# A change to a kernel

A Trainium2 kernel in raw Bass. Each change is traced through the code before it is run; then its result is given, and at the end why.

## The inputs

From the reference program:

~~~python
kernel_name = 'mk_recurrent_d1_jaxref_r8_65c235'
~~~

The reference program's inputs, by name, type and shape:

~~~text
L0_attn_X: float32 [8, 256, 256]
L0_attn_ln_w: float32 [256]
L0_attn_ln_b: float32 [256]
L0_attn_W_in: float32 [256, 768]
L0_attn_b_in: float32 [768]
L0_attn_W_out: float32 [256, 256]
L0_attn_b_out: float32 [256]
L0_ffn_gate_weight: float32 [8, 256]
L0_ffn_gate_up_proj: float32 [8, 1024, 256]
L0_ffn_down_proj: float32 [8, 256, 512]
~~~

## The kernel

This version passes the check below. Parts that the changes do not touch are left out, as marked.

~~~python
from contextlib import ExitStack
import concourse.bass as bass
from concourse import mybir
P = 128
F32 = mybir.dt.float32
F32R = mybir.dt.float32r
I32 = mybir.dt.int32
ALU = mybir.AluOpType
ACT = mybir.ActivationFunctionType
AX_X = mybir.AxisListType.X
B, S, D = 8, 256, 256
NT = B * S // P
TPB = S // P
KD = D // P
E, TOPK = 8, 2
I = 512
KI = I // P
HALF = D // 2
# ... lines 19 to 25 stand in the diff
C_COS = C_UPPER + P
C_SIN = C_COS + TPB * QTR
C_REV = C_SIN + TPB * QTR
C_CONT = C_REV + E * NT
C_GRID = C_CONT + E * NT
C_JOB = C_GRID + E * NT
C_ROW = C_JOB + JOBS * E
C_ALL = C_ROW + 2
class Chain:
    def __init__(self, eng, sem):
        self.eng, self.sem, self.start, self.n, self.i, self.per = eng, sem, 0, 0, None, 0
    def enter(self, i, per):
        self.start, self.n, self.i, self.per = self.start + self.n, 0, i, per
    def leave(self, trips):
        assert self.n == self.per, self.n
        self.start, self.n, self.i = self.start + self.per * trips, 0, None
    def link(self, ins):
        ins.then_inc(self.sem, 1)
        self.n += 1
        at = self.start + self.n
        self.eng.wait_ge(self.sem, at if self.i is None else self.i * self.per + at)
def moe_mix_kernel(nc, x, ln_w, ln_b, w_in, b_in, w_out, b_out, w_gate, w_gu, w_dn, consts, out):
    with ExitStack() as ctx:
        def sb(name, shape, dt=F32):
            return ctx.enter_context(nc.sbuf_tensor(name, shape, dt))
        def sem(name):
# ... lines 52 to 59 stand in the diff
        bias = sb("bias", [2, 4 * D], F32R)
        ones2 = sb("ones2", [2, P], F32R)
        lnwb = sb("lnwb", [P, 2, KD])
        lnb2 = sb("lnb2", [P, KD, 2])
        cst = sb("cst", [P, C_ALL])
        ones = sb("ones", [P, P])
        ident = cst[:, C_IDENT:C_IDENT + P]
        upper = cst[:, C_UPPER:C_UPPER + P]
# ... lines 68 to 81 stand in the diff
        tmp = sb("tmp", [P, ET])
        first = sb("first", [P, ET])
        second = sb("second", [P, ET])
        both = sb("both", [P, ET])
        cum = sb("cum", [P, ET])
        before = sb("before", [P, ET])
        slot = sb("slot", [P, ET])
        rt = sb("rt", [P, 8, NT])
        wts = sb("wts", [P, 2, NT])
        slots_f = sb("slots_f", [P, 2, NT])
        slots_i = sb("slots_i", [P, 2, NT], I32)
# ... lines 93 to 167 stand in the diff
            eng.wait_ge(s, n + CREDIT)
        def start_at_credit(eng, *sems):
            for s in sems:
# ... lines 171 to 198 stand in the diff
            def store(j, u):
# ... lines 200 to 206 stand in the diff
                for u in range(2):
                    load(2 * i + u + 2, u)
                    store(2 * (i - 1) + u, u)
            load(JOBS - 1, (JOBS - 1) % 2)
            for j in range(JOBS - 5, JOBS):
                store(j, j % 2)
            def load_x(t, u, round_):
                wait(sp, s_ost[u], 16 * round_)
                sp.dma_start(xo[:, u, :], x[bass.ds(t * P, P), :]).then_inc(s_xo[u], 16)
# ... lines 216 to 223 stand in the diff
                for u in range(RING):
                    store_out(RING * i + u, u)
                for u in range(RING):
                    load_x(RING * i + u + RING, u, i + 1)
            for t in range(NT - RING, NT):
                store_out(t, t % RING)
            for u in range(RING):
# ... lines 231 to 238 stand in the diff
                for c in range(TOPK):
# ... lines 240 to 250 stand in the diff
                        rows_out, bass.IndirectOffsetOnAxis(slots_i[:, c, t:t + 1], axis=0)
# ... lines 252 to 273 stand in the diff
                act.activation(hT_h[:, w, :, :, :], bank[0][:, :], ACT.Copy).then_inc(s_hTh, 1)
            def copy_right(b, w, u):
                wait(act, s_qkv, TPB * b + u + 1)
                wait(act, s_qTp, b - 1)
                act.activation(qk[:, w, u, :, HALF:D],
                               bank[1 + u][:, :].rearrange("p (a d) -> p a d", a=2)[:, :, HALF:D],
                               ACT.Copy).then_inc(s_right, 1)
            def mix(b):
                wait(act, s_mix, b + 1)
                act.activation(amix[:, :], bank[4][:, 0:KD], ACT.Copy).then_inc(s_amix, 1)
                wait(act, s_amix, b + 1)
                wait(act, s_qTp, b + 1)
                wait(act, s_att, TPB * b)
                for u in range(TPB):
                    for k in range(KD):
                        ins = act.activation(yT_h[:, u, k, :], bank[5][:, u * D + k * P:u * D + (k + 1) * P],
                                             ACT.Copy, scale=amix[:, k:k + 1])
                ins.then_inc(s_yTh, 1)
            def norms(b, w):
                for u in range(TPB):
                    wait(act, s_rope, TPB * b + u + 1)
                    act.activation(ksq[:, u, :], qk[:, w, u, 1, :], ACT.Square,
                                   accum_out=knorm2[:, u:u + 1]).then_inc(s_act, 1)
                wait(act, s_act, TPB * (b + 1))
                wait(act, s_kv, b)
                act.activation(knorm[:, :], knorm2[:, :], ACT.Sqrt).then_inc(s_kn, 1)
            def step(b, w, ahead=2):
                if ahead >= 1:
                    copy_right(b + 1, 1 - w, 0)
                mix(b)
                if ahead >= 2:
                    copy_turned(b + 2, w)
                if ahead >= 1:
                    copy_right(b + 1, 1 - w, 1)
                    norms(b + 1, 1 - w)
            copy_turned(0, 0)
            copy_turned(1, 1)
# ... lines 311 to 350 stand in the diff
                            s_hTq, s_down)
# ... lines 352 to 383 stand in the diff
            pe.matmul(bank[6][:, 0:ET], ones[:, :], before[:, :], start=False, stop=True)
            pe.matmul(bank[6][:, ET:ET + E], ones[:, :],
                      cum[:, :].rearrange("p (e t) -> p e t", e=E)[:, :, NT - 1],
                      start=True, stop=True).then_inc(s_pos, 1)
            def products(o, left, right):
                for k in range(KD):
                    (lh, ll), (rh, rl) = left(k), right(k)
                    for a, c in ((lh, rh), (lh, rl), (ll, rh)):
                        ins = pe.matmul(o, a, c, start=False, stop=(k == KD - 1 and a is ll))
                return ins
            def turn_h(b):
                wait(pe, s_h0, b + 1)
                wait(pe, s_hTl, b)
                for u in range(TPB):
                    for k in range(KD):
                        ins = pe.transpose(bank[0][:, u * D + k * P:u * D + (k + 1) * P],
                                           h0[:, u, k * P:(k + 1) * P], ident)
                ins.then_inc(s_hTp, 1)
            def project(b, w, u):
                t = TPB * b + u
# ... lines 404 to 411 stand in the diff
                ins.then_inc(s_qkv, 1)
            def mix(b, w):
                wait(pe, s_kv, b + 1)
                wait(pe, s_amix, b)
                for k in range(KD):
                    for u in range(TPB):
                        ins = pe.matmul(bank[4][:, k:k + 1], kv[:, u, k * P:(k + 1) * P], krec[:, u:u + 1],
                                        start=(u == 0), stop=(u == TPB - 1))
                ins.then_inc(s_mix, 1)
                wait(pe, s_yTl, b)
                for u in range(TPB):
                    for k in range(KD):
                        ins = pe.transpose(bank[5][:, u * D + k * P:u * D + (k + 1) * P],
                                           qk[:, w, u, 0, k * P:(k + 1) * P], ident)
                ins.then_inc(s_qTp, 1)
            def project_out(b):
                wait(pe, s_yTl, b + 1)
                wait(pe, s_sum, TPB * b)
# ... lines 430 to 434 left out
            def step(b, w, ahead=2):
                if ahead >= 1:
                    project(b + 1, 1 - w, 0)
                mix(b, w)
                if ahead >= 2:
                    turn_h(b + 2)
                if ahead >= 1:
                    project(b + 1, 1 - w, 1)
                project_out(b)
            pe.wait_ge(s_slots, 1)
            pe.wait_ge(s_bias, 1)
            pe.wait_ge(s_wl, 1)
            turn_h(0)
# ... lines 448 to 574 stand in the diff
            top, total, rtotal, m1, m2, i1, den, rden = (rt[:, n, :] for n in range(8))
            wait(dve, s_logit, NT)
            link(dve.tensor_reduce(top, te(logits), AX_X, ALU.max))
            dve.tensor_tensor(et(tmp[:, :]), et(logits), bc(top, NT), ALU.subtract).then_inc(s_shift, 1)
            dve.wait_ge(s_exp, 1)
# ... lines 580 to 583 left out
            dve.wait_ge(s_cst, 16)
# ... lines 585 to 594 left out
            dve.tensor_tensor(before[:, :], cum[:, :], both[:, :], ALU.subtract).then_inc(s_pick, 1)
# ... lines 596 to 606 left out
            link(dve.tensor_scalar(blk_beg[:, :], blk_beg[:, :], float(P), None, ALU.mult))
            link(dve.tensor_tensor(et(slot[:, :]), et(bank[6][:, 0:ET]),
                                   blk_beg[:, :].rearrange("p (e a) -> p e a", a=1).broadcast_to([P, E, NT]), ALU.add))
            for c, pick in enumerate((first, second)):
# ... lines 611 to 624 stand in the diff
                    t = TPB * b + u
                    ins = dve.tensor_scalar(h0[:, u:u + 1, :], xn[:, bass.ds(t, 1), :], mean[:, 1, bass.ds(t, 1)],
                                            rstd[:, 1, bass.ds(t, 1)], ALU.subtract, ALU.mult)
                ins.then_inc(s_h0, 1)
            def low_turned(b, w):
                wait(dve, s_hTh, b + 1)
                dve.tensor_tensor(hT_l[:, w, :, :, :], bank[0][:, :], hT_h[:, w, :, :, :].bitcast(F32),
                                  ALU.subtract).then_inc(s_hTl, 1)
            def rotate(b, w, u):
                t = TPB * b + u
                wait(dve, s_right, t + 1)
                ab = bank[1 + u][:, :].rearrange("p (a d) -> p a d", a=2)
                for o, c in ((rc, C_COS), (rs, C_SIN)):
                    tab = cst[:, c + u * QTR:c + (u + 1) * QTR].rearrange("p (a b f) -> p a b f", a=1, b=1)
                    ins = dve.tensor_tensor(
# ... lines 640 to 642 left out
                ins.then_inc(s_rot, 1)
                wait(dve, s_rot, t + 1)
                dve.tensor_tensor(qk[:, w, u, :, 0:QTR], rc[:, u, :, 0:QTR], rs[:, u, :, QTR:HALF], ALU.subtract)
                dve.tensor_tensor(qk[:, w, u, :, QTR:HALF], rc[:, u, :, QTR:HALF], rs[:, u, :, 0:QTR],
                                  ALU.add).then_inc(s_rope, 1)
            def weigh(b, w):
                wait(dve, s_rope, TPB * (b + 1))
# ... lines 650 to 652 left out
                wait(dve, s_kn, b + 1)
                dve.reciprocal(krec[:, :], knorm[:, :]).then_inc(s_kv, 1)
            def low_mixed(b):
                wait(dve, s_yTh, b + 1)
                for u in range(TPB):
                    for k in range(KD):
                        ins = dve.scalar_tensor_tensor(
                            yT_l[:, u, k, :], bank[5][:, u * D + k * P:u * D + (k + 1) * P], amix[:, k:k + 1],
                            yT_h[:, u, k, :].bitcast(F32), ALU.mult, ALU.subtract)
                ins.then_inc(s_yTl, 1)
            def add_input(b):
                wait(dve, s_att, TPB * (b + 1))
                for u in range(TPB):
                    t = TPB * b + u
                    dve.tensor_tensor(ss[:, bass.ds(t, 1), :], bank[7][:, u * D:(u + 1) * D],
                                      xn[:, bass.ds(t, 1), :], ALU.add).then_inc(s_sum, 1)
            def step(b, w, ahead=3):
                if ahead >= 1:
                    rotate(b + 1, 1 - w, 0)
                low_mixed(b)
                if ahead >= 2:
                    low_turned(b + 2, w)
                if ahead >= 3:
                    normalise(b + 3)
                if ahead >= 1:
                    rotate(b + 1, 1 - w, 1)
                    weigh(b + 1, 1 - w)
                add_input(b)
            normalise(0)
            normalise(1)
            low_turned(0, 0)
            normalise(2)
            low_turned(1, 1)
# ... lines 686 to 733 stand in the diff
    c[:, C_IDENT:C_IDENT + P] = np.eye(P)
    c[:, C_UPPER:C_UPPER + P] = np.triu(np.ones((P, P)), 1)
    inv = (1.0 / np.float32(10000.0) ** (np.arange(0, HALF, 2, dtype=np.float32) / np.float32(HALF))).astype(np.float32)
    ang = (np.arange(S, dtype=np.float32)[:, None] * inv[None, :]).astype(np.float32)
    for at, f in ((C_COS, np.cos), (C_SIN, np.sin)):
        c[:, at:at + TPB * QTR] = f(ang).reshape(TPB, P, QTR).transpose(1, 0, 2).reshape(P, -1)
    c[:, C_REV:C_REV + E * NT] = np.repeat(E - np.arange(E), NT)
    c[:, C_CONT:C_CONT + E * NT] = np.tile((np.arange(NT) > 0), E)
    c[:, C_GRID:C_GRID + E * NT] = np.tile(P * np.arange(NT), E)
# ... lines 743 to 745 left out
def kernel(**inputs):
# ... lines 747 to 753 left out
    w_in = a["L0_attn_W_in"].reshape(D, 3, D)[:, :, perm].reshape(D, 3 * D)
# ... lines 755 to 777 left out
~~~

## The check

Each version is built for the chip and then run in the instruction-level simulator with its race detector on. The run must end, and the outputs must be finite and agree with the reference within bounds. A version can fail by a data race, a semaphore race, a deadlock, NaN or inf, wrong values, a read of memory that it has not written, or a refusal by the build. The simulator fills memory that was never written with NaN and refuses most reads of bytes that still belong to an earlier tile.

## Change 1, to the kernel above

~~~diff
--- before.py
+++ after.py
@@ -19,7 +19,9 @@
 QTR = HALF // 2
 JOBS = (TOPK * NT * P + E * (P - 1)) // P
 EPS = 1e-5
-WORK = 4608
+XCH = 4
+RW = 3
+NA = 4
 CREDIT = 16
 C_IDENT = 0
 C_UPPER = C_IDENT + P
@@ -52,8 +54,9 @@
             return ctx.enter_context(nc.semaphore(name))
         rows_in = nc.dram_tensor("rows_in", [JOBS * P, D], F32, kind="Internal").ap()
         rows_out = nc.dram_tensor("rows_out", [JOBS * P, D], F32, kind="Internal").ap()
-        gu = sb("gu", [P, E, KD, 2 * I])
-        dn = sb("dn", [P, E, KI, D])
+        st_gu = sb("st_gu", [P, KD, 2 * I])
+        gu_h, gu_l = (sb(n, [P, RW, KD, 2 * I], F32R) for n in ("gu_h", "gu_l"))
+        dn_h, dn_l = (sb(n, [P, RW, KI, D], F32R) for n in ("dn_h", "dn_l"))
         win_h, win_l = (sb(n, [P, KD, 3 * D], F32R) for n in ("win_h", "win_l"))
         wout_h, wout_l = (sb(n, [P, KD, D], F32R) for n in ("wout_h", "wout_l"))
         wgate = sb("wgate", [P, KD, E])
@@ -68,14 +71,14 @@
         xs = sb("xs", [P, NT, D])
         xn = sb("xn", [P, NT, D])
         ss = xs
-        bns = sb("bns", [P, 2, NT, 6])
+        bns = sb("bns", [P, NT, 6])
+        sums = sb("sums", [P, 2, NT])
         mean = sb("mean", [P, 2, NT])
         dif = sb("dif", [P, 2, NT])
         var = sb("var", [P, 2, NT])
         std = sb("std", [P, 2, NT])
         rstd = sb("rstd", [P, 2, NT])
         ET = E * NT
-        xcur = sb("xcur", [P, 2, D])
         xnT = sb("xnT", [P, 2, KD, P])
         pr = sb("pr", [P, ET])
         ex = sb("ex", [P, ET])
@@ -93,75 +96,81 @@
         nblk = sb("nblk", [P, E])
         blk_end = sb("blk_end", [P, E])
         blk_beg = sb("blk_beg", [P, E])
-        jobf = sb("jobf", [1, JOBS])
-        jobe = sb("jobe", [1, JOBS], I32)
+        blk_end_i = sb("blk_end_i", [1, E], I32)
+        jobf = sb("jobf", [1, 2, JOBS])
+        jobi = sb("jobi", [1, 2, JOBS], I32)
         jobt = sb("jobt", [1, JOBS * E])
-        work = sb("work", [P, WORK])
-        parts = sb("parts", [P, 3072], F32R)
-        off = [0]
-        def cut(*shape):
-            n = 1
-            for s in shape:
-                n *= s
-            v = work[:, off[0]:off[0] + n]
-            off[0] += n
-            assert off[0] <= WORK
-            names = "abcd"[:len(shape)]
-            if len(shape) > 1:
-                v = v.rearrange(f"p ({' '.join(names)}) -> p {' '.join(names)}", **dict(zip(names, shape)))
-            return v
+        def cutter(tensor, size):
+            at = [0]
+            def cut(*shape):
+                n = 1
+                for d in shape:
+                    n *= d
+                v = tensor[:, at[0]:at[0] + n]
+                at[0] += n
+                assert at[0] <= size
+                names = "abcd"[:len(shape)]
+                if len(shape) > 1:
+                    v = v.rearrange(f"p ({' '.join(names)}) -> p {' '.join(names)}", **dict(zip(names, shape)))
+                return v
+            return cut
+        work_a = sb("work_a", [P, 4864])
+        cut = cutter(work_a, 4864)
         win = cut(KD, 3 * D)
         wout = cut(KD, D)
         brow = cut(4 * D)[0:2, :]
-        bias_h = cut(4 * D)[0:2, :]
-        off[0] = 0
+        bpart = cut(4 * D)[0:2, :]
+        bsum = cut(3 * D)[0:2, :]
+        cut = cutter(work_a, 4864)
         h0 = cut(TPB, D)
         qk = cut(2, TPB, 2, D)
         rc = cut(TPB, 2, HALF)
         rs = cut(TPB, 2, HALF)
         kv = cut(TPB, D)
         ksq = cut(2, D)
-        hT_h, hT_l = (parts[:, n * 1024:(n + 1) * 1024].rearrange("p (w u k q) -> p w u k q", w=2, u=TPB, k=KD)
-                      for n in range(2))
-        yT_h, yT_l = (parts[:, 2048 + n * 512:2048 + (n + 1) * 512].rearrange("p (u k q) -> p u k q", u=TPB, k=KD)
-                      for n in range(2))
+        cut = cutter(sb("parts_a", [P, 3072], F32R), 3072)
+        hT_h, hT_l = (cut(2, TPB, KD, P) for n in range(2))
+        yT_h, yT_l = (cut(TPB, KD, P) for n in range(2))
         small = sb("small", [P, 12])
         knorm2, knorm, krec = (small[:, 2 * n:2 * n + 2] for n in range(3))
         amix = small[:, 6:6 + KD]
-        off[0] = 0
+        work_j = sb("work_j", [P, 4096])
+        cut = cutter(work_j, 4096)
+        st_dn = cut(KI, D)
         xg = cut(2, D)
-        xgT = cut(2, KD, P)
         sil = cut(2, I)
         hid = cut(2, I)
-        hidT = cut(2, KI, P)
         yo = cut(2, D)
-        off[0] = 0
-        RING = 4
-        y1 = cut(RING, D)
-        y2 = cut(RING, D)
-        fo = cut(RING, D)
-        xo = cut(RING, D)
-        zeros = gu[:, E - 1, 0, 0:D]
+        zeros = yo[:, 0, :]
+        cut = cutter(sb("parts_j", [P, 3072], F32R), 3072)
+        xT_h, xT_l = (cut(2, KD, P) for n in range(2))
+        dT_h, dT_l = (cut(2, KI, P) for n in range(2))
+        GRING, RING = 8, 4
+        cut = cutter(work_j, 4096)
+        y1 = cut(GRING, D)
+        y2 = cut(GRING, D)
+        fo = st_gu[:, 0, :].rearrange("p (u d) -> p u d", u=RING)
+        xo = st_gu[:, 1, :].rearrange("p (u d) -> p u d", u=RING)
         bank = [ctx.enter_context(nc.psum_tensor(f"bank{n}", [P, 512], F32)) for n in range(8)]
-        s_x = sem("s_x"); s_cst = sem("s_cst"); s_win = sem("s_win"); s_lnb = sem("s_lnb")
+        s_x = [sem(f"s_x{n}") for n in range(XCH)]; s_cst = sem("s_cst"); s_win = sem("s_win"); s_lnb = sem("s_lnb")
         s_wh = sem("s_wh"); s_wl = sem("s_wl"); s_brow = sem("s_brow"); s_bias = sem("s_bias"); s_wg = sem("s_wg")
-        s_gu = sem("s_gu"); s_zero = sem("s_zero"); s_zfill = sem("s_zfill"); s_scat = sem("s_scat")
+        s_stgu = sem("s_stgu"); s_stdn = sem("s_stdn"); s_ready = sem("s_ready"); s_pool = sem("s_pool"); s_zero = sem("s_zero"); s_zfill = sem("s_zfill"); s_scat = sem("s_scat")
         s_xg = [sem(f"s_xg{n}") for n in range(2)]
         s_yst = [sem(f"s_yst{n}") for n in range(2)]
-        s_gath = [sem(f"s_gath{n}") for n in range(RING)]
+        s_gath = [sem(f"s_gath{n}") for n in range(GRING)]
         s_xo = [sem(f"s_xo{n}") for n in range(RING)]
         s_ost = [sem(f"s_ost{n}") for n in range(RING)]
         s_dve = sem("s_dve"); s_act = sem("s_act")
-        s_ones = sem("s_ones"); s_var = sem("s_var"); s_std = sem("s_std")
-        s_xcur = sem("s_xcur"); s_xTp = sem("s_xTp"); s_xT = sem("s_xT"); s_logit = sem("s_logit")
+        s_ones = sem("s_ones"); s_var = sem("s_var"); s_std = sem("s_std"); s_sums = sem("s_sums")
+        s_xn = sem("s_xn"); s_bsum = sem("s_bsum"); s_xTp = sem("s_xTp"); s_xT = sem("s_xT"); s_logit = sem("s_logit")
         s_shift = sem("s_shift"); s_exp = sem("s_exp"); s_pick = sem("s_pick"); s_pos = sem("s_pos")
         s_slots = sem("s_slots"); s_jobs = sem("s_jobs")
         s_h0 = sem("s_h0"); s_hTp = sem("s_hTp"); s_hTh = sem("s_hTh"); s_hTl = sem("s_hTl"); s_qkv = sem("s_qkv")
         s_rot = sem("s_rot"); s_right = sem("s_right"); s_rope = sem("s_rope"); s_kn = sem("s_kn")
         s_kv = sem("s_kv"); s_mix = sem("s_mix"); s_amix = sem("s_amix"); s_qTp = sem("s_qTp")
         s_yTh = sem("s_yTh"); s_yTl = sem("s_yTl"); s_att = sem("s_att"); s_sum = sem("s_sum")
-        s_jT = sem("s_jT"); s_jx = sem("s_jx"); s_gate = sem("s_gate"); s_up = sem("s_up")
-        s_sil = sem("s_sil"); s_hid = sem("s_hid"); s_hTq = sem("s_hTq"); s_hidT = sem("s_hidT")
+        s_jT = sem("s_jT"); s_jxh = sem("s_jxh"); s_jx = sem("s_jx"); s_gate = sem("s_gate"); s_up = sem("s_up")
+        s_sil = sem("s_sil"); s_hid = sem("s_hid"); s_hTq = sem("s_hTq"); s_dTh = sem("s_dTh"); s_dT = sem("s_dT")
         s_down = sem("s_down"); s_yo = sem("s_yo")
         s_f = sem("s_f"); s_g = sem("s_g"); s_o = sem("s_o")
         def wait(eng, s, n):
@@ -171,28 +180,31 @@
                 eng.sem_inc(s, CREDIT)
         def bc(ap, n, e=E):
             return ap.rearrange("p (a t) -> p a t", a=1).broadcast_to([P, e, n])
+        COMBINED = {b: range((b - NA) * NT // (B - NA), (b - NA + 1) * NT // (B - NA)) for b in range(NA, B)}
         block = ctx.enter_context(nc.Block())
         @block.sync
         def _(sp):
             start_at_credit(sp, *s_xg, *s_yst, *s_xo, *s_ost)
-            sp.dma_start(xs[:, :, :], x.rearrange("(t p) d -> p t d", p=P)).then_inc(s_x, 16)
+            xch = x.rearrange("(t p) d -> p t d", p=P)
+            def load_piece(n):
+                tiles = slice(n * NT // XCH, (n + 1) * NT // XCH)
+                sp.dma_start(xs[:, tiles, :], xch[:, tiles, :]).then_inc(s_x[n], 16)
+            load_piece(0)
             sp.dma_start(cst[:, :], consts).then_inc(s_cst, 16)
             sp.dma_start(wgate[:, :, :], w_gate).then_inc(s_wg, 16)
-            sp.dma_start(win[:, :, :], w_in).then_inc(s_win, 16)
-            sp.dma_start(wout[:, :, :], w_out).then_inc(s_win, 16)
             sp.dma_start(brow[:, 0:3 * D], b_in.broadcast_to([2, 3 * D])).then_inc(s_win, 16)
             sp.dma_start(brow[:, 3 * D:4 * D], b_out.broadcast_to([2, D])).then_inc(s_win, 16)
             sp.dma_start(lnwb[:, 0, :], ln_w).then_inc(s_win, 16)
             sp.dma_start(lnwb[:, 1, :], ln_b).then_inc(s_win, 16)
+            load_piece(1)
+            sp.dma_start(win[:, :, :], w_in).then_inc(s_win, 16)
+            sp.dma_start(wout[:, :, :], w_out).then_inc(s_win, 16)
+            for n in range(2, XCH):
+                load_piece(n)
             sp.wait_ge(s_zero, 1)
             sp.dma_start(rows_in.rearrange("(j p) d -> p j d", p=P),
                          zeros.rearrange("p (a d) -> p a d", a=1).broadcast_to([P, JOBS, D])
                          ).then_inc(s_zfill, 16)
-            for e in range(E):
-                if e == E - 1:
-                    sp.wait_ge(s_zfill, 16)
-                sp.dma_start(gu[:, e, :, :], w_gu[:, e, :, :]).then_inc(s_gu, 16)
-                sp.dma_start(dn[:, e, :, :], w_dn[:, e, :, :]).then_inc(s_gu, 16)
             def load(j, u):
                 wait(sp, s_jT, j - 1)
                 sp.dma_start(xg[:, u, :], rows_in[bass.ds(j * P, P), :]).then_inc(s_xg[u], 16)
@@ -200,7 +212,6 @@
                 wait(sp, s_yo, j + 1)
                 sp.dma_start(rows_out[bass.ds(j * P, P), :], yo[:, u, :]).then_inc(s_yst[u], 16)
             sp.wait_ge(s_scat, 16 * TOPK * NT)
-            wait(sp, s_sum, NT)
             for j in range(4):
                 load(j, j % 2)
             with sp.Fori(1, (JOBS - 3) // 2) as i:
@@ -216,8 +227,7 @@
             def store_out(t, u):
                 wait(sp, s_o, t + 1)
                 sp.dma_start(out[bass.ds(t * P, P), :], xo[:, u, :]).then_inc(s_ost[u], 16)
-            for u in range(2):
-                wait(sp, s_yst[u], 16 * ((JOBS + 1 - u) // 2))
+            wait(sp, s_down, JOBS)
             for u in range(RING):
                 load_x(u, u, 0)
             with sp.Fori(0, NT // RING - 1) as i:
@@ -231,8 +241,46 @@
                 wait(sp, s_ost[u], 16 * (NT // RING))
         @block.gpsimd
         def _(pool):
+            chain = Chain(pool, s_pool)
+            link = chain.link
+            pool.dma_start(st_gu[:, :, :], w_gu[:, 0, :, :]).then_inc(s_stgu, 16)
+            pool.dma_start(st_dn, w_dn[:, 0, :, :]).then_inc(s_stdn, 16)
             pool.memset(zeros, 0.0).then_inc(s_zero, 1)
+            pool.memset(ones2[:, :].bitcast(F32), 1.0)
             pool.memset(ones[:, :], 1.0).then_inc(s_ones, 1)
+            pool.wait_ge(s_ones, 1)
+            def high(out_, in_):
+                n = in_.shape[0]
+                shape = list(in_.shape)
+                one = ones[0:n, 0:1]
+                if len(shape) == 3:
+                    one = one.rearrange("p (a b) -> p a b", a=1)
+                link(pool.tensor_tensor(out_, in_, one.broadcast_to(shape), ALU.mult))
+            def split(e):
+                w = e % RW
+                if e >= RW:
+                    pool.wait_ge(s_down, pool.value_load(blk_end_i[0:1, e - RW:e - RW + 1], min_val=0,
+                                                         max_val=JOBS) + CREDIT)
+                for staged, s_st, hi, lo, src in ((st_gu[:, :, :], s_stgu, gu_h, gu_l, w_gu),
+                                                  (st_dn, s_stdn, dn_h, dn_l, w_dn)):
+                    pool.wait_ge(s_st, 16 * (e + 1))
+                    high(hi[:, w, :, :], staged)
+                    ins = pool.tensor_tensor(lo[:, w, :, :], staged, hi[:, w, :, :].bitcast(F32), ALU.subtract)
+                    link(ins)
+                    if e + 1 < E:
+                        pool.dma_start(staged, src[:, e + 1, :, :]).then_inc(s_st, 16)
+                pool.sem_inc(s_ready, 1)
+            split(0)
+            pool.wait_ge(s_bsum, 1)
+            pool.wait_ge(s_cst, 16)
+            rows = [cst[0:2, C_ROW + n:C_ROW + n + 1].broadcast_to([2, 4 * D]) for n in range(2)]
+            link(pool.tensor_tensor(brow[:, 0:3 * D], brow[:, 0:3 * D], bsum, ALU.add))
+            high(bias[:, :], brow)
+            link(pool.tensor_tensor(bpart, bias[:, :].bitcast(F32), rows[0], ALU.mult))
+            link(pool.tensor_tensor(brow, brow, bias[:, :].bitcast(F32), ALU.subtract))
+            link(pool.tensor_tensor(brow, brow, rows[1], ALU.mult))
+            pool.tensor_tensor(bias[:, :], brow, bpart, ALU.add).then_inc(s_bias, 1)
+            split(1)
             pool.wait_ge(s_slots, 1)
             pool.wait_ge(s_zfill, 16)
             for t in range(NT):
@@ -240,11 +288,15 @@
                     pool.indirect_dma_start(
                         rows_in, bass.IndirectOffsetOnAxis(slots_i[:, c, t:t + 1], axis=0),
                         xn[:, t, :], None).then_inc(s_scat, 16)
+            pool.wait_ge(s_jobs, 1)
+            for e in range(2, E):
+                split(e)
             for u in range(2):
                 wait(pool, s_yst[u], 16 * ((JOBS + 1 - u) // 2))
             for t in range(NT):
-                u = t % RING
-                wait(pool, s_f, t - RING + 1)
+                u = t % GRING
+                if t >= GRING:
+                    wait(pool, s_f, t - GRING + 1)
                 for c, y in enumerate((y1, y2)):
                     pool.indirect_dma_start(
                         y[:, u, :], None,
@@ -252,22 +304,33 @@
                         ).then_inc(s_gath[u], 16)
         @block.scalar
         def _(act):
-            start_at_credit(act, s_act, s_xT, s_hTh, s_right, s_kn, s_amix, s_yTh, s_sil, s_hidT, s_yo, s_g)
+            start_at_credit(act, s_act, s_xT, s_hTh, s_right, s_kn, s_amix, s_yTh, s_sil, s_jxh, s_dTh, s_yo, s_g)
             act.wait_ge(s_win, 16 * 6)
+            act.activation(lnb2[:, :, :], lnwb[:, 1, :].rearrange("p (k a) -> p k a", a=1).broadcast_to([P, KD, 2]),
+                           ACT.Copy).then_inc(s_lnb, 1)
             for k in range(KD):
-                ins = act.activation(win_h[:, k, :], win[:, k, :], ACT.Copy, scale=lnwb[:, 0, k:k + 1])
+                act.activation(win_h[:, k, :], win[:, k, :], ACT.Copy, scale=lnwb[:, 0, k:k + 1])
             act.activation(wout_h[:, :, :], wout[:, :, :], ACT.Copy).then_inc(s_wh, 1)
             act.wait_ge(s_var, 1)
             act.activation(std[:, 0, :], var[:, 0, :], ACT.Sqrt).then_inc(s_std, 1)
-            with act.Fori(0, NT // 2) as i:
-                for u in range(2):
-                    wait(act, s_xTp, 2 * i + u + 1)
-                    wait(act, s_logit, 2 * i + u - 1)
-                    act.activation(xnT[:, u, :, :], bank[u][:, 0:D], ACT.Copy).then_inc(s_xT, 1)
+            act.wait_ge(s_brow, 1)
+            act.activation(bsum[:, 0:2 * D], bank[2][0:2, :], ACT.Copy)
+            act.activation(bsum[:, 2 * D:3 * D], bank[3][0:2, 0:D], ACT.Copy).then_inc(s_bsum, 1)
+            for t in range(NT):
+                wait(act, s_xTp, t + 1)
+                if t >= 2:
+                    wait(act, s_logit, t - 1)
+                act.activation(xnT[:, t % 2, :, :], bank[t % 2][:, 0:D], ACT.Copy).then_inc(s_xT, 1)
+            act.wait_ge(s_shift, 1)
+            act.activation(ex[:, :], tmp[:, :], ACT.Exp).then_inc(s_exp, 1)
+            for t in range(NT):
+                for n, f in enumerate((ACT.Copy, ACT.Square)):
+                    if t > 0:
+                        act.wait_ge(s_sums, 2 * t + n - 1)
+                    act.activation(xnT[:, n, :, :], xn[:, t, :], f, accum_out=sums[:, n, t:t + 1]
+                                   ).then_inc(s_sums, 1)
             act.wait_ge(s_var, 2)
             act.activation(std[:, 1, :], var[:, 1, :], ACT.Sqrt).then_inc(s_std, 1)
-            act.wait_ge(s_shift, 1)
-            act.activation(ex[:, :], tmp[:, :], ACT.Exp).then_inc(s_exp, 1)
             def copy_turned(b, w):
                 wait(act, s_hTp, b + 1)
                 wait(act, s_qkv, TPB * (b - 1))
@@ -311,40 +374,48 @@
             for u in range(TPB):
                 copy_right(0, 0, u)
             norms(0, 0)
-            with act.Fori(0, B // 2 - 1) as i:
+            with act.Fori(0, NA // 2) as i:
                 for w in range(2):
                     step(2 * i + w, w)
-            step(B - 2, 0, ahead=1)
-            step(B - 1, 1, ahead=0)
             def silu(j, u):
                 wait(act, s_gate, j + 1)
                 wait(act, s_hid, j - 1)
                 act.activation(sil[:, u, :], bank[u][:, :], ACT.Silu).then_inc(s_sil, 1)
+            def turned(j, u):
+                wait(act, s_jT, j + 1)
+                wait(act, s_up, j - 1)
+                act.activation(xT_h[:, u, :, :], bank[5][:, 0:D], ACT.Copy).then_inc(s_jxh, 1)
+            def hidden(j, u):
+                wait(act, s_hTq, j + 1)
+                wait(act, s_down, j - 1)
+                act.activation(dT_h[:, u, :, :], bank[4][:, :], ACT.Copy).then_inc(s_dTh, 1)
             def result(j, u, round_):
                 wait(act, s_down, j + 1)
                 wait(act, s_yst[u], 16 * round_)
                 act.activation(yo[:, u, :], bank[6][:, 0:D], ACT.Copy).then_inc(s_yo, 1)
-            def hidden(j, u):
-                wait(act, s_hTq, j + 1)
-                wait(act, s_down, j - 1)
-                act.activation(hidT[:, u, :, :], bank[4][:, :], ACT.Copy).then_inc(s_hidT, 1)
-            wait(act, s_sum, NT)
+            act.wait_ge(s_zfill, 16)
+            turned(0, 0)
+            turned(1, 1)
             silu(0, 0)
             with act.Fori(0, (JOBS - 3) // 2) as i:
                 for u in range(2):
                     j = 2 * i + u
                     silu(j + 1, 1 - u)
                     hidden(j, u)
+                    turned(j + 2, u)
                     result(j, u, i)
             for j in range(JOBS - 3, JOBS):
                 if j + 1 < JOBS:
                     silu(j + 1, (j + 1) % 2)
                 hidden(j, j % 2)
+                if j + 2 < JOBS:
+                    turned(j + 2, j % 2)
                 result(j, j % 2, j // 2)
-            with act.Fori(0, NT // RING) as i:
-                for u in range(RING):
-                    wait(act, s_f, RING * i + u + 1)
-                    act.activation(fo[:, u, :], fo[:, u, :], ACT.Silu).then_inc(s_g, 1)
+            for b in range(NA, B):
+                step(b, b % 2, ahead=min(2, B - 1 - b))
+                for t in COMBINED[b]:
+                    wait(act, s_f, t + 1)
+                    act.activation(fo[:, t % RING, :], fo[:, t % RING, :], ACT.Silu).then_inc(s_g, 1)
         @block.tensor
         def _(pe):
             start_at_credit(pe, s_xTp, s_logit, s_hTp, s_qkv, s_mix, s_qTp, s_att, s_jT, s_gate, s_up,
@@ -352,32 +423,30 @@
             pe.wait_ge(s_cst, 16)
             pe.wait_ge(s_wg, 16)
             def turn_x(t, u):
-                wait(pe, s_xcur, t + 1)
-                wait(pe, s_xT, t - 1)
+                wait(pe, s_xn, t + 1)
+                if t >= 2:
+                    wait(pe, s_xT, t - 1)
                 for k in range(KD):
-                    ins = pe.transpose(bank[u][:, k * P:(k + 1) * P], xcur[:, u, k * P:(k + 1) * P], ident)
+                    ins = pe.transpose(bank[u][:, k * P:(k + 1) * P], xn[:, t, k * P:(k + 1) * P], ident)
                 ins.then_inc(s_xTp, 1)
             def logits(t, u):
                 wait(pe, s_xT, t + 1)
                 lg = bank[7][:, 0:ET].rearrange("p (e t) -> p e t", e=E)
                 for k in range(KD):
-                    ins = pe.matmul(lg[:, :, bass.ds(t, 1)], xnT[:, u, k, :], wgate[:, k, :],
+                    ins = pe.matmul(lg[:, :, t], xnT[:, u, k, :], wgate[:, k, :],
                                     start=(k == 0), stop=(k == KD - 1))
                 ins.then_inc(s_logit, 1)
-            turn_x(0, 0)
-            with pe.Fori(0, NT // 2 - 1) as i:
-                for u in range(2):
-                    turn_x(2 * i + u + 1, 1 - u)
-                    logits(2 * i + u, u)
-            turn_x(NT - 1, 1)
-            logits(NT - 2, 0)
-            logits(NT - 1, 1)
             pe.wait_ge(s_lnb, 1)
             for o, lo, hi in ((bank[2], 0, 2 * D), (bank[3], 2 * D, 3 * D)):
                 for k in range(KD):
                     ins = pe.matmul(o[0:2, 0:hi - lo], lnb2[:, k, :], win[:, k, lo:hi],
                                     start=(k == 0), stop=(k == KD - 1))
             ins.then_inc(s_brow, 1)
+            turn_x(0, 0)
+            for t in range(NT):
+                if t + 1 < NT:
+                    turn_x(t + 1, (t + 1) % 2)
+                logits(t, t % 2)
             pe.wait_ge(s_pick, 1)
             pe.wait_ge(s_ones, 1)
             pe.matmul(bank[6][:, 0:ET], upper, both[:, :], start=True, stop=False)
@@ -404,8 +473,9 @@
                 if u == 0:
                     wait(pe, s_hTl, b + 1)
                     wait(pe, s_rot, TPB * b)
-                    wait(pe, s_kv, b)
                 for o, lo, hi in ((bank[1 + u][:, :], 0, 2 * D), (bank[3 + 3 * u][:, 0:D], 2 * D, 3 * D)):
+                    if u == 0 and lo:
+                        wait(pe, s_kv, b)
                     pe.matmul(o, ones2[:, :], bias[:, lo:hi], start=True, stop=False)
                     ins = products(o, lambda k: (hT_h[:, w, u, k, :], hT_l[:, w, u, k, :]),
                                    lambda k: (win_h[:, k, lo:hi], win_l[:, k, lo:hi]))
@@ -448,127 +518,115 @@
             turn_h(1)
             for u in range(TPB):
                 project(0, 0, u)
-            with pe.Fori(0, B // 2 - 1) as i:
+            with pe.Fori(0, NA // 2) as i:
                 for w in range(2):
                     step(2 * i + w, w)
-            step(B - 2, 0, ahead=1)
-            step(B - 1, 1, ahead=0)
             pe.wait_ge(s_jobs, 1)
-            pe.wait_ge(s_gu, 16 * 2 * E)
-            wait(pe, s_sum, NT)
             def expert(j):
-                return pe.value_load(jobe[0:1, bass.ds(j, 1)], min_val=0, max_val=E - 1)
+                return pe.value_load(jobi[0:1, 0, bass.ds(j, 1)], min_val=0, max_val=E - 1)
+            def place(j):
+                return pe.value_load(jobi[0:1, 1, bass.ds(j, 1)], min_val=0, max_val=RW - 1)
             def turn(j, u, round_):
                 wait(pe, s_xg[u], 16 * (round_ + 1))
                 wait(pe, s_jx, j)
                 for k in range(KD):
                     ins = pe.transpose(bank[5][:, k * P:(k + 1) * P], xg[:, u, k * P:(k + 1) * P], ident)
                 ins.then_inc(s_jT, 1)
-            def half(j, u, e, up):
+            def half(j, u, w, up):
                 wait(pe, s_jx, j + 1)
                 if up:
                     wait(pe, s_hid, j - 1)
                 else:
                     wait(pe, s_sil, j - 1)
+                n = 0
                 for k in range(KD):
-                    ins = pe.matmul(bank[2 * up + u][:, :], xgT[:, u, k, :],
-                                    gu[:, bass.ds(e, 1), k, up * I:(up + 1) * I],
-                                    start=(k == 0), stop=(k == KD - 1))
+                    hi, lo = (g[:, bass.ds(w, 1), k, up * I:(up + 1) * I] for g in (gu_h, gu_l))
+                    for a, c in ((xT_h, hi), (xT_l, hi), (xT_h, lo)):
+                        ins = pe.matmul(bank[2 * up + u][:, :], a[:, u, k, :], c, start=(n == 0),
+                                        stop=(n == 3 * KD - 1))
+                        n += 1
                 ins.then_inc(s_up if up else s_gate, 1)
             def turn_hidden(j, u):
                 wait(pe, s_hid, j + 1)
-                wait(pe, s_hidT, j)
+                wait(pe, s_dT, j)
                 for c in range(KI):
                     ins = pe.transpose(bank[4][:, c * P:(c + 1) * P], hid[:, u, c * P:(c + 1) * P], ident)
                 ins.then_inc(s_hTq, 1)
-            def down(j, u, e):
-                wait(pe, s_hidT, j + 1)
+            def down(j, u, w):
+                wait(pe, s_dTh, j + 1)
                 wait(pe, s_yo, j)
+                wait(pe, s_dT, j + 1)
+                n = 0
                 for c in range(KI):
-                    ins = pe.matmul(bank[6][:, 0:D], hidT[:, u, c, :], dn[:, bass.ds(e, 1), c, :],
-                                    start=(c == 0), stop=(c == KI - 1))
+                    hi, lo = (g[:, bass.ds(w, 1), c, :] for g in (dn_h, dn_l))
+                    for a, b_ in ((dT_h, hi), (dT_l, hi), (dT_h, lo)):
+                        ins = pe.matmul(bank[6][:, 0:D], a[:, u, c, :], b_, start=(n == 0), stop=(n == 3 * KI - 1))
+                        n += 1
                 ins.then_inc(s_down, 1)
+            def weights_of(j):
+                e, w = expert(j), place(j)
+                pe.wait_ge(s_ready, e + 1)
+                return w
             turn(0, 0, 0)
             turn(1, 1, 0)
-            e0 = expert(0)
-            half(0, 0, e0, 0)
-            half(0, 0, e0, 1)
+            w0 = weights_of(0)
+            half(0, 0, w0, 0)
+            half(0, 0, w0, 1)
             with pe.Fori(0, (JOBS - 3) // 2) as i:
                 for u in range(2):
                     j = 2 * i + u
-                    nxt = expert(j + 1)
+                    at = place(j)
+                    nxt = weights_of(j + 1)
                     half(j + 1, 1 - u, nxt, 0)
                     turn_hidden(j, u)
                     turn(j + 2, u, i + 1)
                     half(j + 1, 1 - u, nxt, 1)
-                    down(j, u, expert(j))
+                    down(j, u, at)
             for j in range(JOBS - 3, JOBS):
                 u = j % 2
+                at = place(j)
                 if j + 1 < JOBS:
-                    nxt = expert(j + 1)
+                    nxt = weights_of(j + 1)
                     half(j + 1, 1 - u, nxt, 0)
                 turn_hidden(j, u)
                 if j + 2 < JOBS:
                     turn(j + 2, u, j // 2 + 1)
                 if j + 1 < JOBS:
                     half(j + 1, 1 - u, nxt, 1)
-                down(j, u, expert(j))
+                down(j, u, at)
+            for b in range(NA, B):
+                step(b, b % 2, ahead=min(2, B - 1 - b))
         @block.vector
         def _(dve):
             chain = Chain(dve, s_dve)
             link = chain.link
-            start_at_credit(dve, s_rope, s_xcur, s_h0, s_hTl, s_rot, s_kv, s_yTl, s_sum, s_jx, s_hid, s_f, s_o)
+            start_at_credit(dve, s_rope, s_xn, s_h0, s_hTl, s_rot, s_kv, s_yTl, s_sum, s_jx, s_hid, s_dT, s_f, s_o)
             def statistics(n):
-                me, mo = bns[:, n, :, 1], bns[:, n, :, 4]
+                me, mo = bns[:, :, 1], bns[:, :, 4]
                 link(dve.tensor_tensor(mean[:, n, :], me, mo, ALU.add))
                 link(dve.tensor_tensor(dif[:, n, :], me, mo, ALU.subtract))
                 link(dve.tensor_scalar(mean[:, n, :], mean[:, n, :], 0.5, None, ALU.mult))
                 link(dve.scalar_tensor_tensor(dif[:, n, :], dif[:, n, :], 0.25, dif[:, n, :], ALU.mult, ALU.mult))
-                link(dve.tensor_tensor(var[:, n, :], bns[:, n, :, 2], bns[:, n, :, 5], ALU.add))
+                link(dve.tensor_tensor(var[:, n, :], bns[:, :, 2], bns[:, :, 5], ALU.add))
                 link(dve.scalar_tensor_tensor(var[:, n, :], var[:, n, :], 1.0 / D, dif[:, n, :], ALU.mult, ALU.add))
                 dve.tensor_scalar(var[:, n, :], var[:, n, :], EPS, None, ALU.add).then_inc(s_var, 1)
-            dve.memset(ones2[:, :].bitcast(F32), 1.0)
-            dve.wait_ge(s_win, 16 * 6)
-            dve.tensor_copy(lnb2[:, :, :], lnwb[:, 1, :].rearrange("p (k a) -> p k a", a=1).broadcast_to([P, KD, 2])
-                            ).then_inc(s_lnb, 1)
-            dve.wait_ge(s_x, 16)
-            with dve.Fori(0, NT // 2) as i:
-                chain.enter(i, 2)
-                for u in range(2):
-                    link(dve.bn_stats(bns[:, 0, bass.ds(2 * i + u, 1), :], xs[:, bass.ds(2 * i + u, 1), :]))
-                chain.leave(NT // 2)
+            for t in range(NT):
+                if t % (NT // XCH) == 0:
+                    dve.wait_ge(s_x[t * XCH // NT], 16)
+                ins = dve.bn_stats(bns[:, t, :], xs[:, t, :])
+            link(ins)
             statistics(0)
             dve.wait_ge(s_std, 1)
             link(dve.reciprocal(rstd[:, 0, :], std[:, 0, :]))
-            with dve.Fori(0, NT // 2) as i:
-                for u in range(2):
-                    t = 2 * i + u
-                    wait(dve, s_xTp, t - 1)
-                    for o in (xcur[:, u:u + 1, :], xn[:, bass.ds(t, 1), :]):
-                        ins = dve.tensor_scalar(o, xs[:, bass.ds(t, 1), :], mean[:, 0, bass.ds(t, 1)],
-                                                rstd[:, 0, bass.ds(t, 1)], ALU.subtract, ALU.mult)
-                    ins.then_inc(s_xcur, 1)
-            wait(dve, s_xcur, NT)
+            for t in range(NT):
+                dve.tensor_scalar(xn[:, t, :], xs[:, t, :], mean[:, 0, t:t + 1], rstd[:, 0, t:t + 1],
+                                  ALU.subtract, ALU.mult).then_inc(s_xn, 1)
             dve.wait_ge(s_wh, 1)
             for k in range(KD):
                 dve.scalar_tensor_tensor(win_l[:, k, :], win[:, k, :], lnwb[:, 0, k:k + 1],
                                          win_h[:, k, :].bitcast(F32), ALU.mult, ALU.subtract)
             dve.tensor_tensor(wout_l[:, :, :], wout[:, :, :], wout_h[:, :, :].bitcast(F32),
                               ALU.subtract).then_inc(s_wl, 1)
-            with dve.Fori(0, NT // 2) as i:
-                chain.enter(i, 2)
-                for u in range(2):
-                    link(dve.bn_stats(bns[:, 1, bass.ds(2 * i + u, 1), :], xn[:, bass.ds(2 * i + u, 1), :]))
-                chain.leave(NT // 2)
-            statistics(1)
-            dve.wait_ge(s_brow, 1)
-            dve.tensor_tensor(brow[:, 0:2 * D], bank[2][0:2, :], brow[:, 0:2 * D], ALU.add)
-            link(dve.tensor_tensor(brow[:, 2 * D:3 * D], bank[3][0:2, 0:D], brow[:, 2 * D:3 * D], ALU.add))
-            link(dve.tensor_copy(bias[:, :], brow[:, :]))
-            link(dve.tensor_scalar(bias_h[:, :], bias[:, :].bitcast(F32), cst[0:2, C_ROW:C_ROW + 1], None, ALU.mult))
-            link(dve.tensor_tensor(brow[:, :], brow[:, :], bias[:, :].bitcast(F32), ALU.subtract))
-            dve.scalar_tensor_tensor(bias[:, :], brow[:, :], cst[0:2, C_ROW + 1:C_ROW + 2], bias_h[:, :],
-                                     ALU.mult, ALU.add).then_inc(s_bias, 1)
             et = lambda a: a.rearrange("p (e t) -> p e t", e=E)
             te = lambda a: a.rearrange("p (e t) -> p t e", e=E)
             logits = bank[7][:, 0:ET]
@@ -611,14 +669,27 @@
                 link(dve.tensor_tensor(tmp[:, :], slot[:, :], pick[:, :], ALU.mult))
                 link(dve.tensor_reduce(slots_f[:, c, :], te(tmp[:, :]), AX_X, ALU.add))
             dve.tensor_copy(slots_i[:, :, :], slots_f[:, :, :]).then_inc(s_slots, 1)
+            dve.wait_ge(s_slots, 1)
+            link(dve.tensor_copy(blk_end_i[:, :], blk_end[0:1, :]))
             jt = jobt[:, :].rearrange("p (j e) -> p j e", e=E)
             link(dve.tensor_tensor(jt, cst[0:1, C_JOB:C_JOB + JOBS * E].rearrange("p (j e) -> p j e", e=E),
                                    blk_end[0:1, :].rearrange("p (a e) -> p a e", a=1).broadcast_to([1, JOBS, E]),
                                    ALU.is_ge))
-            link(dve.tensor_reduce(jobf[:, :], jt, AX_X, ALU.add))
-            dve.tensor_scalar(jobe[:, :], jobf[:, :], float(E - 1), None, ALU.min).then_inc(s_jobs, 1)
+            link(dve.tensor_reduce(jobf[:, 0, :], jt, AX_X, ALU.add))
+            link(dve.tensor_scalar(jobf[:, 0, :], jobf[:, 0, :], float(E - 1), None, ALU.min))
+            link(dve.tensor_copy(jobf[:, 1, :], jobf[:, 0, :]))
+            for m in range(RW, E, RW):
+                link(dve.tensor_scalar(jobt[:, 0:JOBS], jobf[:, 0, :], float(m), -float(RW), ALU.is_ge, ALU.mult))
+                link(dve.tensor_tensor(jobf[:, 1, :], jobf[:, 1, :], jobt[:, 0:JOBS], ALU.add))
+            dve.tensor_copy(jobi[:, :, :], jobf[:, :, :]).then_inc(s_jobs, 1)
+            dve.wait_ge(s_sums, 2 * NT)
+            link(dve.tensor_scalar(mean[:, 1, :], sums[:, 0, :], 1.0 / D, None, ALU.mult))
+            link(dve.tensor_tensor(dif[:, 1, :], mean[:, 1, :], mean[:, 1, :], ALU.mult))
+            link(dve.scalar_tensor_tensor(var[:, 1, :], sums[:, 1, :], 1.0 / D, dif[:, 1, :], ALU.mult, ALU.subtract))
+            dve.tensor_scalar(var[:, 1, :], var[:, 1, :], EPS, None, ALU.add).then_inc(s_var, 1)
             dve.wait_ge(s_std, 2)
             link(dve.reciprocal(rstd[:, 1, :], std[:, 1, :]))
+            dve.wait_ge(s_bias, 1)
             def normalise(b):
                 wait(dve, s_hTp, b)
                 for u in range(TPB):
@@ -686,48 +757,54 @@
             for u in range(TPB):
                 rotate(0, 0, u)
             weigh(0, 0)
-            with dve.Fori(0, (B - 4) // 2) as i:
+            with dve.Fori(0, NA // 2) as i:
                 for w in range(2):
                     step(2 * i + w, w)
-            for b in range(B - 4, B):
-                step(b, b % 2, ahead=B - 1 - b)
             def turned(j, u):
-                wait(dve, s_jT, j + 1)
+                wait(dve, s_jxh, j + 1)
                 wait(dve, s_up, j - 1)
-                dve.tensor_copy(xgT[:, u, :, :], bank[5][:, 0:D]).then_inc(s_jx, 1)
+                dve.tensor_tensor(xT_l[:, u, :, :], bank[5][:, 0:D], xT_h[:, u, :, :].bitcast(F32),
+                                  ALU.subtract).then_inc(s_jx, 1)
             def product(j, u):
                 wait(dve, s_up, j + 1)
                 wait(dve, s_sil, j + 1)
                 wait(dve, s_hTq, j - 1)
                 dve.tensor_tensor(hid[:, u, :], bank[2 + u][:, :], sil[:, u, :], ALU.mult).then_inc(s_hid, 1)
+            def hidden(j, u):
+                wait(dve, s_dTh, j + 1)
+                wait(dve, s_down, j - 1)
+                dve.tensor_tensor(dT_l[:, u, :, :], bank[4][:, :], dT_h[:, u, :, :].bitcast(F32),
+                                  ALU.subtract).then_inc(s_dT, 1)
             turned(0, 0)
             turned(1, 1)
             product(0, 0)
             with dve.Fori(0, (JOBS - 3) // 2) as i:
                 for u in range(2):
+                    hidden(2 * i + u, u)
                     turned(2 * i + u + 2, u)
                     product(2 * i + u + 1, 1 - u)
-            for j in range(JOBS - 3, JOBS - 1):
+            for j in range(JOBS - 3, JOBS):
+                hidden(j, j % 2)
                 if j + 2 < JOBS:
                     turned(j + 2, j % 2)
-                product(j + 1, (j + 1) % 2)
-            def mixture(t, u, round_):
-                dve.wait_ge(s_gath[u], 2 * 16 * (round_ + 1))
-                wait(dve, s_o, t - RING + 1)
-                link(dve.tensor_scalar(fo[:, u, :], y1[:, u, :], wts[:, 0, bass.ds(t, 1)], None, ALU.mult))
-                dve.scalar_tensor_tensor(fo[:, u, :], y2[:, u, :], wts[:, 1, bass.ds(t, 1)], fo[:, u, :],
-                                         ALU.mult, ALU.add).then_inc(s_f, 1)
-            with dve.Fori(0, NT // RING) as i:
-                chain.enter(i, 2 * RING)
-                for u in range(RING):
-                    mixture(RING * i + u, u, i)
-                for u in range(RING):
-                    t = RING * i + u
+                if j + 1 < JOBS:
+                    product(j + 1, (j + 1) % 2)
+            for b in range(NA, B):
+                step(b, b % 2, ahead=B - 1 - b)
+                for t in COMBINED[b]:
+                    u, g = t % RING, t % GRING
+                    dve.wait_ge(s_gath[g], 2 * 16 * (t // GRING + 1))
+                    if t >= RING:
+                        wait(dve, s_o, t - RING + 1)
+                    link(dve.tensor_scalar(fo[:, u, :], y1[:, g, :], wts[:, 0, t:t + 1], None, ALU.mult))
+                    dve.scalar_tensor_tensor(fo[:, u, :], y2[:, g, :], wts[:, 1, t:t + 1], fo[:, u, :],
+                                             ALU.mult, ALU.add).then_inc(s_f, 1)
+                for t in COMBINED[b]:
+                    u = t % RING
                     wait(dve, s_g, t + 1)
-                    link(dve.tensor_tensor(fo[:, u, :], ss[:, bass.ds(t, 1), :], fo[:, u, :], ALU.mult))
-                    wait(dve, s_xo[u], 16 * (i + 1))
+                    link(dve.tensor_tensor(fo[:, u, :], ss[:, t, :], fo[:, u, :], ALU.mult))
+                    wait(dve, s_xo[u], 16 * (t // RING + 1))
                     dve.tensor_tensor(xo[:, u, :], xo[:, u, :], fo[:, u, :], ALU.add).then_inc(s_o, 1)
-                chain.leave(NT // RING)
 def _constants():
     import numpy as np
     c = np.zeros((P, C_ALL), np.float32)
~~~

### Trace

1. Hunks in order.
- Constants: WORK is dropped; XCH=4, RW=3 and NA=4 are added.
- SBUF: resident gu/dn become the stage st_gu plus F32R rings gu_h/gu_l/dn_h/dn_l of 3 slots. bns shrinks, sums is added, xcur is removed, and blk_end_i, jobf and jobi change.
- Views: work splits into work_a and work_j, parts into parts_a and parts_j. zeros lies in yo, fo/xo in st_gu, y1/y2 (8 deep) over work_j.
- Semaphores: s_x becomes a list; s_stgu, s_stdn, s_ready, s_pool, s_sums, s_xn, s_bsum, s_jxh, s_dTh and s_dT are new.
- sync: x arrives in pieces, weight loads go, the s_sum wait goes, and s_down replaces s_yst.
- gpsimd: split(e), bias arithmetic, 8-deep gather.
- scalar: lnb2, bsum, sums, turned; experts now stand between attention batches.
- tensor: brow goes first, x loops are unrolled, three-term expert matmuls, steps NA..B-1 come after the jobs, and the s_sum wait goes.
- vector: the matching reorder.

2. Space. Bytes per partition:
- gu pair 49152, dn pair 24576, st_gu 8192, win pair 12288, wout pair 4096: 98304.
- wgate 64, bias 4096, ones2 512, lnwb and lnb2 32, cst 1210*4=4840, ones 512: 108360.
- xs and xn 32768, bns 384, sums 128, five statistics 640, xnT 2048: 144328.
- nine ET tiles 4608, rt/wts/slots 896, blocks and jobs 2000: 151832.
- work_a 19456, parts_a 12288, small 48, work_j 16384, parts_j 12288: 212296.

The Trainium skill's SBUF page gives about 208 KiB usable, 212992 bytes. It fits with a few hundred to spare; small rounding does not use that up. Cutters: work_a 1536+512+1024+1024+768=4864; work_j 1024+512+1024+1024+512=4096; parts_j 512*2+1024*2=3072. All exact.

3. Do brow, bsum and win get overwritten early? `dve.wait_ge(s_bias, 1)` precedes normalise, which writes h0 over win. s_bias follows pool's read of bsum, which follows s_bsum and s_brow. PE waits s_bias before project, so ACT's qk and ksq writes follow too. Closed.

4. Credits. s_xn, s_jxh, s_dTh and s_dT are in start_at_credit and read through `wait`. s_sums, s_bsum, s_ready and s_x are read with plain wait_ge and start at 0. split's wait on s_down adds CREDIT. s_win collects six DMAs, matching 16*6. Consistent.

5. Statistics of xn. Instruction (t,n) reuses xnT[:, n] after s_sums reaches 2t+n-1, so t=1,n=0 waits for 1 and t=15,n=1 for 30. PE's logits reads are closed by s_shift after s_logit NT. The vector engine reads sums after 32. Var is E[x^2]-mean^2 on normalised data, sound.

6. Weight ring. split(0..2) do not wait; split(3) waits for s_down at blk_end[0]. Its value_load follows `pool.wait_ge(s_jobs, 1)`, after the linked blk_end_i copy. place subtracts 3 at 3 and at 6: experts 6,7 give 0,1. The stage DMA follows the linked subtraction, and `pool.sem_inc(s_ready, 1)` also follows that link, so it is no bare trailing increment. Could PE wait for e before down(j) that pool needs? Only if e-1 and e-2 are empty; with 4096 assignments over 8 experts that is unlikely. No hang.

7. zeros in yo: ACT waits `act.wait_ge(s_zfill, 16)` before any yo write. y1/y2 over work_j: pool waits both s_yst totals, 20 and 19 stores. xo over st_gu: sp waits s_down 39, and PE then has passed s_ready 8 for the clamped expert 7. Closed.

8. Attention to experts, with `wait(pe, s_sum, NT)` removed. After step(3), bank 0 holds turn_h(5), banks 1, 2, 3 and 6 batch 4. turn(0) writes bank 5, whose readers ended before s_yTl 4, which project_out(3) waits for. half(0) waits s_jx 1; the vector engine issues that after all phase-one work, and it needs s_jxh 1, which ACT issues after its own phase one. Both readers are done. Closed.

9. Experts back to attention, PE step(4). Which readers of expert banks has PE waited for?
- Banks 0 to 3: turn_hidden(38) waits s_hid 39, which implies s_sil 39.
- Bank 4: down(38) waits s_dT 39. Bank 5: half waits s_jx 39.
- Bank 6: down(38) writes it and increments s_down to 39. ACT's `result(38)` reads `bank[6][:, 0:D]` after s_down 39 and a wait on s_yst[0] of 16*19, then raises s_yo to 39. PE's only s_yo wait is in down: `wait(pe, s_yo, j)`, reaching 38.

10. Does step(4) bring another edge before bank 6 is written?
- project(5,1,0) waits s_hTl 6, s_rot 10 and s_kv 5, all raised in phase one (low_turned(5), rotate(4), weigh(4)). It writes banks 1 and 3.
- mix(4) waits s_kv 5, s_amix 4 and s_yTl 4, all from phase one.
- turn_h(6) waits s_h0 7 (normalise(6), in the vector engine's step(3)) and s_hTl 6.
- project(5,1,1) has no wait, since all stand under `if u == 0`; it writes bank[2] and `bank[3 + 3 * u][:, 0:D]`, that is bank 6.

None comes from ACT after result(38); ACT's next increment, s_right from copy_right(5,0), is not awaited by PE here. So ACT's read and PE's write of the same bank 6 bytes are unordered. ACT may even sit on the store of job 36 meanwhile. The Trainium skill's PSUM page says same-bank, same-quadrant access by two engines is not arbitrated, and asks for a semaphore guard.

11. The remainder. fo has 4 slots and COMBINED takes four tiles per batch, with s_o t-3 from t=4; gathers reuse 8 slots behind s_f t-7. No further fault.

12. The static gap on bank 6 at the end of the jobs exists on every schedule, and nothing earlier fails. An ordering-based detector should report it: ACT's copy of job 38's result against PE's v projection of batch 5. The margin in time is the only thing in its favour.

Verdict before the run: it fails with a data race (chance of passing: 10 in 100).

### Result

The version failed with a data race.

~~~text
PsumBankConflict: PSUM bank conflict (core 0): PE WRITE(bank6) and the earlier Activation READ(bank6) both use PSUM bank 6, partitions 0-31, and nothing orders them: the earlier instruction is Activation instruction #264 and engine PE is only synchronized with Activation instructions through #263.
Prior Instruction I-1007 : ACT Activation wait:S[s_yst0]>=320 out=[dt.float32@work_j_set+3584:[[4096, 128], [1, 256]]] in=[dt.float32@bank6_set:[[512, 128], [1, 256]], 0, 1, 0] func=ActivationFunctionType.Copy  update:S[s_yo]++1
Current Instruction I-2236 :  PE Matmult out=[dt.float32@bank6_set:[[512, 128], [1, 256]]] in=[dt.float32r@bias_set+512:[[1024, 2], [1, 256]], dt.float32r@ones2_set:[[128, 2], [1, 128]]] start_tensor_calc=True stop_tensor_calc=False tile_size=(32, 128) tile_position=(0, 0) 
~~~

## Trying a fix

Steps 9 and 10 found this: Activation #264 (I-1007) is `result(38)`, its s_yst0 target 320 being 16*19+CREDIT; I-2236 is the bias matmul of `project(5, 1, 1)`. PE's sync stops at #263. The repair makes PE await s_yo 39 before the late steps.

~~~diff
--- before.py
+++ after.py
@@ -595,4 +595,5 @@
                     half(j + 1, 1 - u, nxt, 1)
                 down(j, u, at)
+            wait(pe, s_yo, JOBS)
             for b in range(NA, B):
                 step(b, b % 2, ahead=min(2, B - 1 - b))
~~~

`result` raises s_yo once per job, so JOBS plus CREDIT is reached exactly when the last copy out of bank 6 has ended, and every later PE write follows it. The copy needs only s_down 39 and the store of job 36, neither behind PE's new wait, so no cycle arises. Banks 0 to 5 are already guarded. The remaining risk is a fault in the late batches or the combine, which the stopped run did not reach. Chance of passing: 86 in 100.

The patched version passed the check.

The pass confirms that `wait(pe, s_yo, JOBS)` closes the reported pair and that the late batches and the combine, which the forecast left open, hold on this input; the patched version was not run on a chip. The patch cures the fault and keeps the whole change. It gives up the overlap of the last copy with `project(5, 1, 0)`, `mix(4)` and `turn_h(6)`. A wait directly before `project(5, 1, 1)` would also cover bank 6.

## Why change 1 failed

The rule is in the message and the Trainium skill's PSUM page: two engines on one bank and quadrant need ordering. In the earlier kernel the jobs ran after all attention, so nothing wrote bank 6 after the last result, and a wait that reached only the result before it was enough. By that page a chip can be harmed too: where the two accesses coincide, an error is raised and the read may be wrong. The failing version was not run on a chip.

The trace in hindsight. The forecast before the run was right, and by the real cause. Steps 9 and 10 decided it, and both agree with the message. The recounts hold: 212296 bytes, 20 and 19 stores, 16*19 before the credit. Step 6 rests on a guess about the data, "unlikely", that two neighbouring experts are not both empty. Step 8 relies on `weigh`, partly left out, for bank 6. The failing run does not settle doubts about later code, but the patched version keeps the ring, the overlays and the 8-slot gather, so its pass supports steps 2 to 7 and 11 on that input. It adds no wait at the handoff from attention to the jobs, so its pass supports step 8 as well. By the code as step 6 reads it, an input that leaves two neighbouring experts empty between two that `jobi` names would leave PE and pool waiting for each other, so its "No hang" is not general. No run shown tried such an input.

To carry over. When a change places a second phase after a loop that used the same PSUM banks, check for each bank that the new phase's first write is ordered, directly or through other waits, after the last trip's reads: an in-loop wait of the form `wait(pe, s_yo, j)` by itself leaves the final read uncovered.
